# A change to a kernel

A Trainium2 kernel in raw Bass. Each change is traced through the code before it is run; then its result is given, and at the end why.

## The inputs

From the reference program:

~~~python
kernel_name = 'mk_vit_tower_postln_d4_tok_img1024_r4_0de6cd'
~~~

The reference program's inputs, by name, type and shape:

~~~text
x: float32 [32, 3, 96, 96]
L0_tok_W: float32 [256, 768]
L0_tok_b: float32 [256]
L0_tok_cls_token: float32 [1, 1, 256]
L0_tok_pos_embedding: float32 [1, 37, 256]
L0_attn_Wq: float32 [256, 256]
L0_attn_Wk: float32 [256, 256]
L0_attn_Wv: float32 [256, 256]
L0_attn_Wout: float32 [256, 256]
L0_attn_bout: float32 [256]
L0_ffn_Wr: float32 [256, 8]
L0_ffn_Wg: float32 [8, 256, 512]
L0_ffn_Wu: float32 [8, 256, 512]
L0_ffn_Wd: float32 [8, 512, 256]
L1_attn_splat_positions: float32 [64, 256]
L1_attn_splat_log_scales: float32 [64]
L1_attn_splat_amplitudes: float32 [64]
L1_attn_Wv: float32 [256, 256]
L1_attn_Wo: float32 [256, 256]
L1_ffn_w_gate: float32 [16, 256]
L1_ffn_w1_e: float32 [16, 128, 256]
L1_ffn_w3_e: float32 [16, 128, 256]
L1_ffn_w2_e: float32 [16, 256, 128]
L1_ffn_w1_s: float32 [256, 256]
L1_ffn_w3_s: float32 [256, 256]
L1_ffn_w2_s: float32 [256, 256]
L2_attn_Wq: float32 [256, 256]
L2_attn_Wk: float32 [256, 256]
L2_attn_Wv: float32 [256, 256]
L2_attn_Wf1: float32 [256, 32]
L2_attn_Wf2: float32 [32, 512]
L2_attn_Wg1: float32 [256, 32]
L2_attn_Wg2: float32 [32, 256]
L2_attn_Wo: float32 [256, 256]
L2_attn_norm_w: float32 [256]
L2_ffn_w_gate: int32 [768, 256]
L2_ffn_w_up: int32 [768, 256]
L2_ffn_w_down: int32 [256, 768]
L3_attn_Wqkv_w: float32 [768, 256]
L3_attn_Wqkv_b: float32 [768]
L3_attn_conv_w: float32 [256, 256, 3]
L3_attn_conv_b: float32 [256]
L3_attn_out_w: float32 [256, 256]
L3_attn_out_b: float32 [256]
L3_ffn_r1_w: float32 [128, 262]
L3_ffn_r1_b: float32 [128]
L3_ffn_r2_w: float32 [32, 128]
L3_ffn_w_up: float32 [32, 1024, 256]
L3_ffn_w_down: float32 [32, 256, 512]
L3_ffn_a_up: float32 [16, 256, 256]
L3_ffn_a_down: float32 [16, 256, 128]
~~~

## The kernel

This version passes the check below. Parts that the changes do not touch are left out, as marked.

~~~python
from contextlib import ExitStack
import numpy as np
import concourse.bass as bass
from concourse import mybir
F32 = mybir.dt.float32
I32 = mybir.dt.int32
U32 = mybir.dt.uint32
ALU = mybir.AluOpType
ACT = mybir.ActivationFunctionType
AX = mybir.AxisListType.X
LAYERS = 8
P = 128
B = 32
T = 37
SP = 64
D = 256
KD = D // P
NG = 4
GI = B // NG
GN = GI * T
NT = B * T
NP = B // 2
HEADS = 16
HD = 16
CP = T + 2
UNIT = 6 * P
RING = 4 * UNIT
AR = 19600
LEVELS = 6
LN_EPS = 1e-5
FFNS = {"L0": (8, 4), "L1": (18, 1), "L3": (16, 1)}
CONST = {}
def build_constants():
# ... lines 34 to 66 left out
    at = 0
# ... lines 68 to 76 left out
def bcast(ap, at, n):
    dims = list(ap.ap)
    return bass.AP(ap.tensor, ap.offset, dims[:at + 1] + [[0, n]] + dims[at + 1:])
def tower(nc, inp, out, scratch):
    ctx = ExitStack()
    with ctx:
        def sb(name, shape, dt=F32):
            return ctx.enter_context(nc.sbuf_tensor(name, shape, dt))
        def sem(name):
            return ctx.enter_context(nc.semaphore(name))
        hP = sb("hP", [P, KD, B, SP])
# ... lines 88 to 91 left out
        ring = sb("ring", [P, 2, RING])
        cst = sb("cst", [P, CONSTS.shape[1]])
        wA = sb("wA", [P, 6656])
        arena = sb("arena", [P, AR])
        zcol = sb("zcol", [P, 1])
        epscol = sb("epscol", [P, 1])
        PS = ctx.enter_context(nc.psum_tensor("PS", [P, 8, 512], F32))
        def const(name):
            at, n = CONST[name]
            return cst[:, at:at + n]
        ident = const("ident")
# ... lines 103 to 111 left out
        def hpair(k, p):
            return hP[:, k, 2 * p:2 * p + 2, :].rearrange("q a t -> q (a t)")
# ... lines 114 to 120 left out
        dve_step = sem("dve_step")
# ... lines 122 to 132 left out
        def dve_then(ins):
            steps["dve"] += 1
            ins.then_inc(dve_step, 1)
            nc.vector.wait_ge(dve_step, steps["dve"])
# ... lines 137 to 140 left out
        def block_before(eng, n):
            eng.wait_ge(h_ready, NG * (n + 1))
# ... lines 143 to 159 left out
        def ln_dve(layer):
            v = nc.vector
            for g in range(NG):
# ... lines 163 to 165 left out
                v.tensor_tensor(xc[:, :, sl], acc[:, :, sl], bcast(PS[:, g, 0:GN], 0, KD),
                                ALU.subtract).then_inc(xc_ready, 1)
# ... lines 168 to 175 left out
        def ln_act(layer):
            a = nc.scalar
            for g in range(NG):
                n = NG * layer + g + 1
                sl = slice(g * GN, (g + 1) * GN)
                a.wait_ge(xc_ready, n)
                a.activation(acc[:, :, sl], xc[:, :, sl], ACT.Square).then_inc(sq_ready, 1)
            for g in range(NG):
                n = NG * layer + g + 1
                sl = slice(g * GN, (g + 1) * GN)
                a.wait_ge(var_ready, n)
                ins = a.activation(rs[:, sl], PS[:, NG + g, 0:GN], ACT.Ln, bias=epscol[:, 0:1])
            act_then(ins)
# ... lines 189 to 194 stand in the diff
            pool = nc.gpsimd
            pool.memset(hP[:, :, :, :], 0.0).then_inc(pads_zeroed, 1)
            pool.memset(aT[:, :, :, :], 0.0).then_inc(pads_zeroed, 1)
            pool.memset(zcol[:, :], 0.0).then_inc(pads_zeroed, 1)
            pool.memset(epscol[:, :], LN_EPS).then_inc(pads_zeroed, 1)
        def start_engine(eng):
            eng.wait_ge(cst_loaded, 16)
            eng.wait_ge(pads_zeroed, 4)
        GT = GI * (T - 1)
# ... lines 204 to 210 left out
        def tok_sync():
            sp = nc.sync
            sp.dma_start(wA[:, 0:6 * D + 2 * (T + 2)], inp["tok_w"]).then_inc(wA_loaded, 16)
            for g in range(NG):
                sp.dma_start(tok_x[:, g].rearrange("q k n -> q (k n)"), inp["patches"][g]).then_inc(x_loaded[g], 16)
# ... lines 216 to 257 left out
                    ins = v.scalar_tensor_tensor(out=compact(acc[:, c, g * GN:(g + 1) * GN]),
                                                 in0=compact(PS[:, 2 * g + c, 0:GN]), scalar=bias[c],
                                                 in1=hgroup(c, g), op0=ALU.add, op1=ALU.add)
                ins.then_inc(res_ready, 1)
# ... lines 262 to 297 stand in the diff
                        if n >= 4:
                            pe.wait_ge(qk_evac, m * NQK + n - 3)
                        for k in range(KD):
                            mm = pe.matmul(PS[:, n % 4, 0:GN], w[:, k, c * P:(c + 1) * P], hgroup(k, g),
# ... lines 302 to 314 stand in the diff
            for g in range(NG):
                for dst, bias, scale in ((q_s, qbias, 0.25), (k_s, kbias, 1.0)):
                    for c in range(4):
                        a.wait_ge(qk_ready, m * NQK + n + 1)
                        a.activation(dst[:, c, g * GN:(g + 1) * GN], PS[:, n % 4, 0:GN], ACT.Identity,
                                     bias=bias[c], scale=scale).then_inc(qk_evac, 1)
# ... lines 321 to 489 stand in the diff
        a0_wk = w0(1024).rearrange("q (k n) -> q k n", k=2)
        a0_wv = w0(512).rearrange("q (k n) -> q k n", k=2)
        a0_wo = w0(512).rearrange("q (k n) -> q k n", k=2)
        a0_b = w0(2)
        def block0_loads():
            block_before(nc.sync, 0)
            nc.sync.dma_start(wA[:, 0:w0.at], inp["attn0"]).then_inc(wA_loaded, 16)
        def block0_pe():
# ... lines 498 to 501 left out
            project_pe(a0_wo, lambda pe: pe.wait_ge(aT_ready, NP))
# ... lines 503 to 530 left out
        FFN_STEP, FFN_OG, FFN_RING, FFN_CB, FFN_END = {}, {}, {}, {}, {}
# ... lines 532 to 541 left out
        def ffn_loop(eng, n, body, last=None):
# ... lines 543 to 546 left out
        def ffn_sync(n, wait_combine):
            sp = nc.sync
            E, U, w, r = FFN[n]
            S = 2 * NG * U
            def weights(i, s):
                if n > 1 or not isinstance(i, int):
                    before = FFN_STEP[n] if isinstance(i, int) else FFN_STEP[n] + i * S - S + (s + 1) * NG * U
                    sp.wait_ge(ffn_down, before)
                src = inp[w][bass.ds(2 * i + s, 1)].rearrange("a q n -> q (a n)")
                sp.dma_start(ring[:, s, 0:U * UNIT], src).then_inc(ring_full[s], 16)
            def combine(i, s):
                if not isinstance(i, int):
                    sp.wait_ge(ffn_out, FFN_OG[n] + i * 2 * NG - 2 * NG + (s + 1) * NG)
                row = scratch[r, bass.ds(2 * i + s, 1), :]
                sp.dma_start(cb[:, s, :], row.broadcast_to([P, NT])).then_inc(cb_full[s], 16)
            for s in range(2):
                weights(0, s)
            wait_combine(sp)
# ... lines 565 to 570 left out
        def ffn_pe(n, weights_ready=None):
            pe = nc.tensor
            U = FFN[n][1]
            order = ffn_order(n)
            S = len(order)
            def body(i, first):
                base = FFN_STEP[n] + i * S
                ogs = FFN_OG[n] + i * 2 * NG
                def out_product(x, step, ogs):
# ... lines 580 to 583 left out
                    for c in range(KD):
                        at = u * UNIT + 4 * P + c * P
# ... lines 586 to 588 left out
                for x, (s, g, u) in enumerate(order):
# ... lines 590 to 597 left out
                    for b in range(2):
                        for k in range(KD):
                            at = u * UNIT + (2 * b + k) * P
# ... lines 601 to 611 left out
        def ffn_act(n):
            a = nc.scalar
            order = ffn_order(n)
            def body(i, first):
                for x in range(len(order)):
# ... lines 617 to 620 left out
                    a.activation(sg[:, x % 2, :], PS[:, 2 * (x % 2), 0:GN], ACT.Silu).then_inc(ffn_sg, 1)
# ... lines 622 to 627 left out
        def ffn_dve(n):
# ... lines 629 to 631 left out
            S = len(order)
            v.wait_ge(acc_begun, (n + 1) // 2)
            def body(i, first):
# ... lines 635 to 641 left out
                def add_output(s, g, i, peeled):
# ... lines 643 to 647 left out
                    src = PS[:, 4 + 2 * (g % 2):6 + 2 * (g % 2), 0:GN]
                    if r is None:
                        if s:
                            v.wait_ge(ffn_acc, og - 3)
                        v.tensor_tensor(tmp[:, g % 2], src, acc[:, :, sl], ALU.add).then_inc(ffn_out, 1)
# ... lines 653 to 657 left out
                    v.tensor_tensor(tmp[:, g % 2], src, bcast(cb[:, s, sl], 0, KD), ALU.mult).then_inc(ffn_out, 1)
                    v.wait_ge(ffn_out, og + 1)
                    v.tensor_tensor(acc[:, :, sl], acc[:, :, sl], tmp[:, g % 2], ALU.add).then_inc(ffn_acc, 1)
                for x, (s, g, u) in enumerate(order):
                    hidden(x)
                    if u == 0:
                        if x:
                            add_output(*order[x - 1][:2], i, first)
                        elif not first:
                            add_output(1, NG - 1, i - 1, False)
# ... lines 668 to 675 stand in the diff
            v.memset(reset, 1.0).then_inc(dve_step, 1)
            steps["dve"] += 1
            for i in range(R):
# ... lines 679 to 681 left out
            thr = per(m8[:, :, k - 1], E)
# ... lines 683 to 686 left out
            dve_then(v.tensor_reduce(room, gt, AX, ALU.add))
            dve_then(v.tensor_scalar(room, room, -1.0, float(k), ALU.mult, ALU.add))
            dve_then(v.tensor_tensor(pre, pre, per(room, E), ALU.is_le))
# ... lines 690 to 721 left out
        def combine_dve(c, E):
            v = nc.vector
            v.wait_ge(combT_ready, c + 1)
            src = PS[0:E, 0:4, :].rearrange("q b (a t) -> q (b a) t", t=SP)[:, :, 0:T]
            v.tensor_copy(g_T[0:E].rearrange("q (a t) -> q a t", t=T), src).then_inc(combT_copied, 1)
# ... lines 727 to 732 left out
        def block1_sync():
            nc.sync.dma_start(gate_w[:, :], inp["gates"]).then_inc(gate_loaded, 16)
# ... lines 735 to 743 left out
        def block1_act():
# ... lines 745 to 747 left out
            a.activation(tile3(g_e, 8), tile3(g_e, 8), ACT.Exp).then_inc(gate_exp, 1)
            ffn_act(1)
            ln_act(1)
        def block1_dve():
# ... lines 752 to 758 left out
            v.tensor_tensor(e, lg, per(g_m8[:, :, 0], 8), ALU.subtract).then_inc(gate_shifted, 1)
# ... lines 760 to 763 left out
            v.tensor_tensor(c, c, per(g_rec[:, 0:16], 8), ALU.mult).then_inc(comb_ready, 1)
# ... lines 765 to 800 left out
        def block2_sync():
            nc.sync.wait_ge(h_ready, NG * 2)
            nc.sync.dma_start(wA[:, 0:w2.at - D - 2], inp["splat"]).then_inc(wA_loaded, 16)
            nc.sync.dma_start(sp_p[0:S2, :], inp["splat_side"]).then_inc(wA_loaded, 16)
        def block2_pe():
# ... lines 806 to 825 left out
            def turn(p):
                if p >= 2:
                    pe.wait_ge(sp_gt_ready, p - 1)
                pe.transpose(PS[:, p % 2, 0:S2], sp_g[0:S2, 2 * p:2 * p + 2, :].rearrange("q a t -> q (a t)"),
                             ident[0:S2, 0:S2]).then_inc(sp_t_ready, 1)
            def moments(p):
# ... lines 832 to 834 left out
                for i in range(2):
                    rws = slice(i * SP, i * SP + T)
                    mm = pe.matmul(PS[0:S2, 2 + i, 0:D], sp_gt[rws, p % 2, :], sp_v[rws, p, :], start=True, stop=True)
                mm.then_inc(sp_m_ready, 1)
            def outputs(p):
# ... lines 840 to 843 left out
                for i in range(2):
                    g = sp_g[0:S2, 2 * p + i, 0:T]
                    for c in range(KD):
                        at = (2 * c + i) * T
                        pe.matmul(PS[:, 4 + p % 2, at:at + T], sp_m[0:S2, p % 2, i, c * P:(c + 1) * P], g,
                                  start=True, stop=True)
                    at = (4 + i) * T
# ... lines 851 to 862 left out
        def block2_act():
# ... lines 864 to 870 left out
            a.activation(sp_col[0:S2, 0:1], sp_p[0:S2, D:D + 1], ACT.Exp).then_inc(sp_scale_ready, 1)
# ... lines 872 to 957 left out
        def block3_dve():
# ... lines 959 to 962 left out
            E = 16
# ... lines 964 to 1030 left out
        def block4_pe():
# ... lines 1032 to 1056 left out
            def pair(p):
# ... lines 1058 to 1066 left out
                for r in (0, 2, 1, 3):
                    if r % 2:
                        pe.wait_ge(row_tile_done, tile_count["n"] - 1)
                    for i in range(2):
                        for c in range(2):
                            tok = slice((2 * p + i) * T, (2 * p + i + 1) * T)
                            at = ((r % 2) * 2 + c) * T
# ... lines 1074 to 1099 left out
                for lv in range(LV):
# ... lines 1101 to 1105 left out
                    right = gs_L[:, lv % 2, :] if lv < LEVELS else gs_s[:, i4, :]
                    for i in range(2):
                        rws = slice(i * SP, i * SP + T)
# ... lines 1109 to 1118 left out
                for lv in range(LV):
                    if lv < LEVELS:
                        pe.wait_ge(gs_lf2, LEVELS * p + lv + 1)
                        pe.wait_ge(gs_qr, LEVELS * p + lv + 1)
                        left, right = gs_Lf[:, lv % 2], gs_qR[:, lv % 2]
                    else:
                        left, right = gs_sT, gs_qT
# ... lines 1126 to 1135 left out
                for i in range(2):
                    rws = slice(i * SP, i * SP + T)
# ... lines 1138 to 1152 left out
        def block4_act():
# ... lines 1154 to 1211 left out
            for p in range(NP):
                a.wait_ge(gs_ogt, p + 1)
                src = PS[:, p % 6, 0:D].rearrange("q (c i t) -> q c i t", c=2, i=2)
# ... lines 1215 to 1238 left out
        def block4_dve():
# ... lines 1240 to 1247 left out
            for p in range(NP):
# ... lines 1249 to 1258 left out
                def masked(lv):
# ... lines 1260 to 1264 left out
                    src = PS[:, 2:4, 0:4 * T].rearrange("q b (h t) -> q b h t", h=4)
# ... lines 1266 to 1270 left out
                for lv in range(LV):
                    v.wait_ge(gs_p1, LV * p + lv + 1)
                    src = PS[:, lv % 2, :]
                    if lv == 0:
                        v.tensor_tensor(gs_ok, src, gs_E[:, 0, :], ALU.mult).then_inc(gs_okm, 1)
                    elif lv < LEVELS:
                        v.tensor_tensor(gs_t, src, gs_E[:, lv % 2, :], ALU.mult).then_inc(gs_okm, 1)
                        v.wait_ge(gs_okm, LV * p + lv + 1)
                        dve_then(v.tensor_tensor(gs_ok, gs_ok, gs_t, ALU.add))
                    else:
                        v.tensor_tensor(gs_ok, gs_ok, src, ALU.add).then_inc(gs_okm, 1)
# ... lines 1282 to 1289 left out
                v.tensor_tensor(qv, ok, per(gs_col[:, 0:8], M), ALU.subtract).then_inc(gs_sub, 1)
# ... lines 1291 to 1293 left out
                v.tensor_tensor(qv, qv, per(gs_col[:, 16:24], M), ALU.mult).then_inc(gs_qv_ready, 1)
# ... lines 1295 to 1301 left out
                for lv in range(LV):
                    v.wait_ge(gs_p2, LV * p + lv + 1)
                    b = 2 + 2 * (lv % 2)
                    src = PS[:, b:b + 2, 0:4 * T].rearrange("q b (h t) -> q b h t", h=4)
                    m = bcast(bcast(const("lmask")[:, lv * T:(lv + 1) * T], 0, 4), 0, 2)
                    dst = gs_tB if lv else gs_B
                    v.tensor_tensor(dst.rearrange("q (b h) t -> q b h t", b=2), src, m, ALU.mult).then_inc(gs_bm, 1)
# ... lines 1309 to 1335 left out
        def block5_sync():
            nc.sync.wait_ge(ffn_down, FFN_STEP[5])
            for x in range(2):
                nc.sync.dma_start(ring[:, x, 0:QW].bitcast(I32), inp["ffn2"][:, x * QW:(x + 1) * QW]).then_inc(int_loaded, 16)
# ... lines 1340 to 1364 left out
        def block6_sync():
            nc.sync.wait_ge(h_ready, NG * 6)
            nc.sync.dma_start(wA[:, 0:w6.at - D], inp["attn3"]).then_inc(wA_loaded, 16)
            nc.sync.dma_start(a6_vb, inp["v_bias"].broadcast_to([P, D])).then_inc(wA_loaded, 16)
        def block6_pe():
# ... lines 1370 to 1374 left out
            pe.wait_ge(aT_ready, 2 * NP)
            n = 0
            for g in range(NG):
                for c in range(4):
                    if n >= 4:
                        pe.wait_ge(qk_evac, 2 * NQK + n - 3)
# ... lines 1381 to 1388 left out
            project_pe(a6_wo, lambda e: e.wait_ge(aT_ready, 3 * NP))
            ln_pe(6)
        def block6_act():
# ... lines 1392 to 1397 left out
            for n in range(16):
                g, c = n // 4, n % 4
                a.wait_ge(qk_ready, 2 * NQK + n + 1)
# ... lines 1401 to 1415 left out
        E7, CAP = 32, int(1.25 * NT / 32)
# ... lines 1417 to 1420 left out
        w7 = carve(wA, 6656)
# ... lines 1422 to 1427 left out
        X = r7(NTL * D).rearrange("q (i n) -> q i n", i=NTL)
# ... lines 1429 to 1431 left out
        def overlay():
            c = carve(arena, AR)
            c(front)
            return c
# ... lines 1436 to 1448 left out
        G8 = 8 * CAP
        pick = o3(NTL * G8).rearrange("q (i n) -> q i n", i=NTL)
        xe = o3(2 * E7 * CAP).rearrange("q (k n) -> q k n", k=2)
        ye = o3(16 * D).rearrange("q (p n) -> q p n", p=16)
        ex_sg, ex_h = [o3(2 * 4 * CAP).rearrange("q (s n) -> q s n", s=2) for _ in range(2)]
        place, wbc = [o3(2 * GN).rearrange("q (s n) -> q s n", s=2) for _ in range(2)]
        gwT = rs[0:16, :]
        router_dve, router_pe, router_act = sem("router_dve"), sem("router_pe"), sem("router_act")
        ROUTER = {name: n + 1 for names in (
            ("compact", "last_tile_zeroed", "squares", "stats", "stats_copied", "psum_zeroed", "shifted", "scores",
# ... lines 1459 to 1461 left out
        (r_x_ready, r_x_evac, r_h1p, r_h1, r_gw, r_gw_evac, gw_stored, pick_ready, xe_ready, xe_evac, ex_full0,
         ex_full1, ex_up, ex_sg_ready, ex_hid, ex_down, ex_out, pl_ready, wbc_ready, place_ready, sc_ready, sc_added,
         r_sl_used) = [sem("r_" + x) for x in (
             "x_ready", "x_evac", "hidden_ready", "gelu_ready", "group_ready", "group_evac", "group_stored",
# ... lines 1466 to 1475 stand in the diff
            sp.wait_ge(h_ready, NG * 7)
            for x in range(2):
                if x == 0:
                    sp.wait_ge(ffn_down, FFN_STEP[7])
                sp.dma_start(ring[:, x, :], inp["experts"][x]).then_inc(ex_full[x], 16)
            sp.wait_ge(h_ready, NG * 8)
# ... lines 1482 to 1493 stand in the diff
                sp.wait_ge(gw_stored, 16)
                sp.wait_ge(sc_added, NG)
            ffn_sync(7, combined)
        def flat(banks, rows_, n):
            return [(b, min(512, n - 512 * j)) for j, b in enumerate(banks)]
        def block7_pe():
# ... lines 1500 to 1502 left out
            for i, n in TILES:
                if i >= 8:
                    pe.wait_ge(r_x_evac, i - 7)
                for k in range(KD):
                    mm = pe.transpose(PS[0:n, i % 8, k * P:(k + 1) * P], xc[:, k, i * P:i * P + n], ident)
# ... lines 1508 to 1524 left out
            pe.wait_ge(router_dve, ROUTER["scores"])
# ... lines 1526 to 1534 left out
            for i, n in TILES:
                mm = pe.transpose(PS[0:n, 4, i * E7:(i + 1) * E7], slotT[0:E7, i * P:i * P + n], ident[0:E7, 0:E7])
            mm.then_inc(router_pe, 1)
            pe.wait_ge(r_gw_evac, NG)
            for q in range(4):
# ... lines 1540 to 1547 left out
                mm.then_inc(xe_ready, 1)
            pe.wait_ge(xe_evac, 4)
            def down(x, e):
                pe.wait_ge(ex_hid, e + 1)
# ... lines 1552 to 1578 stand in the diff
                def spread(q):
                    n = g * 16 + q
                    if n >= 2:
                        pe.wait_ge(place_ready, n - 1)
                    w = e2[0:E7, q * P:(q + 1) * P]
                    pe.matmul(PS[:, 2 * (q % 2), 0:GN], w, slotT[0:E7, sl], start=True, stop=True)
                    pe.matmul(PS[:, 2 * (q % 2) + 1, 0:GN], w, keptW[0:E7, sl], start=True,
                              stop=True).then_inc(pl_ready, 1)
                spread(0)
                for q in range(16):
# ... lines 1589 to 1593 left out
                    for c in range(KD):
                        mm = pe.matmul(PS[:, 4 + 2 * (g % 2) + c, 0:GN], ye[:, q, c * P:(c + 1) * P],
# ... lines 1596 to 1603 left out
        def block7_act():
            a = nc.scalar
            block_before(a, 7)
            for i, n in TILES:
# ... lines 1608 to 1610 left out
                a.activation(X[0:n, i, :], PS[0:n, i % 8, 0:D], ACT.Copy).then_inc(r_x_evac, 1)
# ... lines 1612 to 1615 left out
                a.activation(h1[:, g * GN:(g + 1) * GN], PS[:, 4 + g, 0:GN], ACT.Gelu, bias=r1b).then_inc(r_h1, 1)
            a.wait_ge(router_dve, ROUTER["shifted"])
            a.activation(small[0], small[0], ACT.Exp).then_inc(router_act, 1)
            for q in range(4):
# ... lines 1620 to 1631 stand in the diff
                if n >= 2:
                    a.wait_ge(place_ready, n - 1)
                a.activation(wbc[:, n % 2, :], PS[:, 2 * (n % 2) + 1, 0:GN], ACT.Copy).then_inc(wbc_ready, 1)
            ffn_act(7)
            ln_act(7)
        def block7_dve():
# ... lines 1638 to 1645 left out
            dve_then(v.tensor_reduce(stat[:, :, 0], X, AX, ALU.add))
# ... lines 1647 to 1674 left out
            v.tensor_tensor(pr, lg, per(c7[:, 0:NTL], E7), ALU.subtract).then_inc(router_dve, 1)
# ... lines 1676 to 1691 left out
            S = lambda x: x[0:E7]
# ... lines 1693 to 1722 left out
            v.tensor_copy(slot[:, 0:NTL - 1, :], PS[:, 4, 0:(NTL - 1) * E7].rearrange("q (i e) -> q i e", e=E7))
            dve_then(v.tensor_copy(slot[0:LASTN, NTL - 1, :], PS[0:LASTN, 4, (NTL - 1) * E7:NTL * E7]))
            v.memset(PS[:, 4, :], 0.0).then_inc(router_dve, 1)
            for q in range(4):
                if q:
                    v.wait_ge(xe_ready, q)
                for i in range(NTL):
                    ins = v.tensor_tensor(pick[:, i, :].rearrange("q (e c) -> q e c", c=CAP), bcast(const("iota"), 0, 8),
                                          per(slot[:, i, q * 8:(q + 1) * 8], CAP), ALU.is_equal)
# ... lines 1732 to 1762 stand in the diff
                    n = g * 16 + q
                    v.wait_ge(wbc_ready, n + 1)
                    if n >= 2:
# ... lines 1766 to 1770 left out
                    v.scalar_tensor_tensor(out=place[:, q % 2, :], in0=PS[:, 2 * (q % 2), 0:GN],
                                           scalar=const("slotno"), in1=wbc[:, q % 2, :], op0=ALU.is_equal,
                                           op1=ALU.mult).then_inc(place_ready, 1)
                v.wait_ge(sc_ready, g + 1)
                sl = slice(g * GN, (g + 1) * GN)
# ... lines 1776 to 1800 left out
        def finish_act():
            for i, n in TILES:
                nc.scalar.wait_ge(turned, i + 2)
                nc.scalar.activation(yout[0:n, i, :], PS[0:n, i % 8, 0:D], ACT.Copy).then_inc(y_ready, 1)
# ... lines 1805 to 1810 left out
        def _(sp):
# ... lines 1812 to 1823 left out
        def _(pool):
# ... lines 1825 to 1829 left out
        def _(pe):
# ... lines 1831 to 1842 left out
        def _(act):
# ... lines 1844 to 1854 left out
        def _(dve):
# ... lines 1856 to 1866 left out
def rows(w):
# ... lines 1868 to 1873 left out
def units(wg, wu, wd):
    e, _, f = wg.shape
# ... lines 1876 to 1880 left out
def lay_out(i):
# ... lines 1882 to 1912 left out
    down = t(i["L3_ffn_w_down"]).reshape(32, 4, P, D).transpose(0, 2, 1, 3).reshape(32, P, -1)
# ... lines 1914 to 1921 left out
def kernel(**inputs):
# ... lines 1923 to 1926 left out
    inp = {k[3:]: nc.dram_tensor(k, v.shape, mybir.dt.from_np(v.dtype), kind="ExternalInput").ap()
# ... lines 1928 to 1933 left out
~~~

## The check

Each version is built for the chip and then run in the instruction-level simulator with its race detector on. The run must end, and the outputs must be finite and agree with the reference within bounds. A version can fail by a data race, a semaphore race, a deadlock, NaN or inf, wrong values, a read of memory that it has not written, or a refusal by the build. The simulator fills memory that was never written with NaN and refuses most reads of bytes that still belong to an earlier tile.

## Change 1, to the kernel above

~~~diff
--- before.py
+++ after.py
@@ -189,6 +189,8 @@
             for g in range(NG):
                 sl = slice(g * GN, (g + 1) * GN)
                 a.activation(rs[:, sl], rs[:, sl], ACT.Exp, scale=-0.5).then_inc(rstd_ready, 1)
+        def per(ap, n):
+            return bass.AP(ap.tensor, ap.offset, list(ap.ap) + [[0, n]])
         def start_sync():
             nc.sync.dma_start(cst[:, :], inp["consts"]).then_inc(cst_loaded, 16)
         def start_pool():
@@ -262,36 +264,33 @@
         ma = carve(arena, AR)
         q_s = ma(4 * NT).rearrange("q (c n) -> q c n", c=4)
         k_s = ma(4 * NT).rearrange("q (c n) -> q c n", c=4)
-        v_s = ma(NP * HEADS * 17).rearrange("q (p h d) -> q p h d", p=NP, h=HEADS)
-        pt_s = ma(2 * 592).rearrange("q (s r n) -> q s r n", s=2, r=4)
-        dg_s = ma(2 * 592).rearrange("q (s r n) -> q s r n", s=2, r=4)
-        sm_s = ma(592).rearrange("q (r n) -> q r n", r=4)
-        st_s = ma(2 * 592).rearrange("q (s r n) -> q s r n", s=2, r=4)
+        v_s = ma((B + 1) * 8 * 17).rearrange("q (s h d) -> q s h d", s=B + 1, h=8)
+        p_s = ma(2 * HEADS * SP).rearrange("q (s h j) -> q s h j", s=2, h=HEADS)
+        pt_s = ma(2 * 8 * 2 * T).rearrange("q (s m i t) -> q s m i t", s=2, m=8, i=2)
         o_s = ma(2 * D).rearrange("q (s n) -> q s n", s=2)
-        mx2_s = ma(32).rearrange("q (s h) -> q s h", s=2)
-        rec_s = ma(16)
+        mx2_s = ma(2 * HEADS).rearrange("q (s h) -> q s h", s=2)
+        rec_s = ma(HEADS)
         qk_evac = sem("qk_evac")
         qk_ready = sem("qk_ready")
         v_ready = sem("v_ready")
         v_evac = sem("v_evac")
-        ones_set = sem("ones_set")
-        psum_set = sem("psum_set")
+        pads_set = sem("pads_set")
         s_ready = sem("s_ready")
-        s_read = sem("s_read")
-        dg_ready = sem("dg_ready")
-        st_ready = sem("st_ready")
-        st_masked = sem("st_masked")
+        shifted = sem("shifted")
+        p_ready = sem("p_ready")
+        turned_ready = sem("turned_ready")
         pt_ready = sem("pt_ready")
         o_ready = sem("o_ready")
         on_ready = sem("on_ready")
         ot_ready = sem("ot_ready")
         aT_ready = sem("aT_ready")
-        NQK = 8 * NG
         row_tile_done = sem("row_tile_done")
         tile_count = {"n": 0}
+        NQK = 8 * NG
+        NV = B + 1
         def heads_pe(m, wq, wk, wv):
             pe = nc.tensor
-            n = 0
+            n, nv = 0, 0
             for g in range(NG):
                 for w in (wq, wk):
                     for c in range(4):
@@ -302,13 +301,20 @@
                                            start=(k == 0), stop=(k == KD - 1))
                         mm.then_inc(qk_ready, 1)
                         n += 1
-                for p in range(4 * g, 4 * g + 4):
-                    if p >= 4:
-                        pe.wait_ge(v_evac, m * NP + p - 3)
+                for _ in range(GI if g < NG - 1 else GI + 1):
+                    if nv >= 4:
+                        pe.wait_ge(v_evac, m * NV + nv - 3)
                     for k in range(KD):
-                        mm = pe.matmul(PS[:, 4 + p % 4, 0:D], hpair(k, p), wv[:, k, :],
-                                       start=(k == 0), stop=(k == KD - 1))
+                        if nv == 0:
+                            left, rws = hP[:, k, 0, :], slice(SP, P)
+                        elif nv == B:
+                            left, rws = hP[:, k, B - 1, :], slice(0, SP)
+                        else:
+                            left, rws = hP[:, k, nv - 1:nv + 1, :].rearrange("q a t -> q (a t)"), slice(0, P)
+                        mm = pe.matmul(PS[rws, 4 + nv % 4, 0:D], left, wv[:, k, :], start=(k == 0),
+                                       stop=(k == KD - 1))
                     mm.then_inc(v_ready, 1)
+                    nv += 1
         def heads_act(m, qbias, kbias):
             a = nc.scalar
             n = 0
@@ -321,169 +327,160 @@
                         n += 1
         def heads_dve(m, vbias):
             v = nc.vector
-            v.memset(v_s[:, :, :, 16:17], 1.0).then_inc(ones_set, 1)
-            for p in range(NP):
-                v.wait_ge(v_ready, m * NP + p + 1)
-                src = PS[:, 4 + p % 4, 0:D].rearrange("q (h d) -> q h d", h=HEADS)
-                if vbias is None:
-                    ins = v.tensor_copy(v_s[:, p, :, 0:16], src)
-                else:
-                    ins = v.tensor_tensor(v_s[:, p, :, 0:16], src, vbias.rearrange("q (h d) -> q h d", h=HEADS),
-                                          ALU.add)
+            v.memset(v_s[:, :, :, 16:17], 1.0)
+            v.memset(p_s[:, :, :, T:SP], 0.0).then_inc(pads_set, 1)
+            for nv in range(NV):
+                v.wait_ge(v_ready, m * NV + nv + 1)
+                for e in range(2):
+                    if (nv, e) in ((0, 0), (B, 1)):
+                        continue
+                    rws = slice(e * SP, (e + 1) * SP)
+                    mine = lambda x: x[rws].rearrange("q (c e r d) -> q c e r d", c=2, e=2, r=4)[:, :, e]
+                    src, dst = mine(PS[:, 4 + nv % 4, 0:D]), v_s[rws, nv, :, 0:16].rearrange("q (c r) d -> q c r d", c=2)
+                    if vbias is None:
+                        ins = v.tensor_copy(dst, src)
+                    else:
+                        ins = v.tensor_tensor(dst, src, mine(vbias), ALU.add)
                 ins.then_inc(v_evac, 1)
         def head(ap, h, img):
             return ap[32 * (h % 4):32 * (h % 4) + HD, h // 4, img * T:(img + 1) * T]
         def attend_pe(a, m):
             pe = nc.tensor
             pe.wait_ge(qk_evac, NQK * (m + 1) + (16 if a == 2 else 0))
-            pe.wait_ge(v_evac, NP * (m + 1))
-            pe.wait_ge(psum_set, a + 1)
-            def head_products(p, bank, left, right, fresh):
+            pe.wait_ge(v_evac, NV * (m + 1))
+            pe.wait_ge(pads_set, m + 1 + a + 1)
+            def scores(p, between=None):
+                n = a * NP + p
+                if p >= 2:
+                    pe.wait_ge(shifted, n - 1)
                 for r in (0, 2, 1, 3):
                     if r % 2:
                         pe.wait_ge(row_tile_done, tile_count["n"] - 1)
                     for i in range(2):
                         for c in range(4):
-                            at = (r % 2) * 148 + c * T
-                            mm = pe.matmul(PS[i * SP:i * SP + T, bank + r // 2, at:at + T],
-                                           head(left, 4 * c + r, 2 * p + i), head(right, 4 * c + r, 2 * p + i),
-                                           start=fresh, stop=True, skip_group_check=True)
-                    if r % 2 == 0:
+                            at = ((r % 2) * 4 + c) * T
+                            mm = pe.matmul(PS[i * SP:i * SP + T, 2 * (p % 2) + r // 2, at:at + T],
+                                           head(q_s, 4 * c + r, 2 * p + i), head(k_s, 4 * c + r, 2 * p + i),
+                                           start=True, stop=True)
+                    if r != 3:
                         mm.then_inc(row_tile_done, 1)
                         tile_count["n"] += 1
-                    if r == 1:
-                        mm.then_inc(row_tile_done, 1)
-                        tile_count["n"] += 1
-                return mm
-            def scores(p):
+                    if r == 2 and between:
+                        between()
+                mm.then_inc(s_ready, 1)
+            def turn_scores(p):
                 n = a * NP + p
-                if p >= 2:
-                    pe.wait_ge(s_read, n - 1)
-                head_products(p, 2 * (p % 2), q_s, k_s, True).then_inc(s_ready, 1)
-            def transposed(p):
-                n = a * NP + p
-                pe.wait_ge(dg_ready, n + 1)
+                pe.wait_ge(p_ready, n + 1)
                 if p:
-                    pe.wait_ge(st_masked if a else pt_ready, (n - NP if a else n))
-                for c in range(2):
-                    pe.matmul(PS[:, 4 + c, 0:8 * T], const("blk"),
-                              dg_s[:, p % 2, 2 * c:2 * c + 2, :].rearrange("q r n -> q (r n)"),
-                              start=True, stop=False, skip_group_check=True)
-                head_products(p, 4, k_s, q_s, False).then_inc(st_ready, 1)
+                    pe.wait_ge(pt_ready, n)
+                for x in range(8):
+                    mm = pe.transpose(PS[:, 4 + x // 4, (x % 4) * P:(x % 4 + 1) * P],
+                                      p_s[:, p % 2, 2 * x:2 * x + 2, :].rearrange("q h j -> q (h j)"), ident)
+                mm.then_inc(turned_ready, 1)
             def values(p):
                 n = a * NP + p
                 pe.wait_ge(pt_ready, n + 1)
                 if p:
                     pe.wait_ge(on_ready, n)
-                for i in range(2):
-                    for h in range(HEADS):
-                        rows = slice(i * SP, i * SP + T)
-                        mm = pe.matmul(PS[rows, 6, h * 17:(h + 1) * 17],
-                                       pt_s[rows, p % 2, h % 4, (h // 4) * T:(h // 4 + 1) * T], v_s[rows, p, h, :],
-                                       start=True, stop=True)
+                    pe.wait_ge(aT_ready, n)
+                for e in range(2):
+                    rows = slice(e * SP, e * SP + T)
+                    for i in range(2):
+                        for c2 in range(2):
+                            for r in range(4):
+                                at = (c2 * 4 + r) * 17
+                                mm = pe.matmul(PS[i * SP:i * SP + T, 6 + e, at:at + 17],
+                                               pt_s[rows, p % 2, 2 * r + c2, i, :],
+                                               v_s[rows, 2 * p + i - e + 1, c2 * 4 + r, :], start=True, stop=True)
                 mm.then_inc(o_ready, 1)
             def turn(p):
                 n = a * NP + p
                 pe.wait_ge(on_ready, n + 1)
-                if p:
-                    pe.wait_ge(aT_ready, n)
                 for c in range(KD):
-                    mm = pe.transpose(PS[:, 7, c * P:(c + 1) * P], o_s[:, p % 2, c * P:(c + 1) * P], ident)
+                    mm = pe.transpose(PS[:, 6, 256 + c * P:256 + (c + 1) * P], o_s[:, p % 2, c * P:(c + 1) * P],
+                                      ident)
                 mm.then_inc(ot_ready, 1)
             scores(0)
+            scores(1)
             for p in range(NP):
-                if p + 1 < NP:
-                    scores(p + 1)
-                if p:
-                    values(p - 1)
-                transposed(p)
-                if p:
-                    turn(p - 1)
-            values(NP - 1)
+                turn_scores(p)
+                before = (lambda: turn(p - 1)) if p else None
+                if p + 2 < NP:
+                    scores(p + 2, before)
+                elif before:
+                    before()
+                values(p)
             turn(NP - 1)
         def attend_dve(a, m):
             v = nc.vector
             v.wait_ge(qk_evac, NQK * (m + 1) + (16 if a == 2 else 0))
-            v.wait_ge(ones_set, m + 1)
-            v.wait_ge(v_evac, NP * (m + 1))
+            v.wait_ge(v_evac, NV * (m + 1))
             v.memset(PS[:, 0:4, :], 1.0)
-            v.memset(PS[:, 6, :], 1.0).then_inc(psum_set, 1)
-            v.wait_ge(psum_set, a + 1)
-            ident2 = const("i2")
-            def maxima(p):
+            v.memset(PS[:, 6:8, :], 1.0).then_inc(pads_set, 1)
+            v.wait_ge(pads_set, m + 1 + a + 1)
+            def shift(p):
                 n = a * NP + p
-                mx_s = mx2_s[:, p % 2]
+                src = PS[:, 2 * (p % 2):2 * (p % 2) + 2, 0:8 * T].rearrange("q b (h j) -> q b h j", h=8)
+                dst = p_s[:, p % 2, :, 0:T]
+                mx = mx2_s[:, p % 2]
                 v.wait_ge(s_ready, n + 1)
-                if n >= 2:
-                    v.wait_ge(dg_ready, n - 1)
-                src = PS[:, 2 * (p % 2):2 * (p % 2) + 2, 0:8 * T].rearrange("q b (h j) -> q b h j", h=8)
+                if p >= 2:
+                    v.wait_ge(shifted, n - 1)
+                    v.wait_ge(turned_ready, n - 1)
                 if a:
-                    v.tensor_tensor(sm_s.rearrange("q (b r) (c j) -> q b (r c) j", b=2, c=4), src,
-                                    bcast(bcast(const("negi"), 0, 8), 0, 2), ALU.add).then_inc(s_read, 1)
-                    v.wait_ge(s_read, n + 1)
-                    dve_then(v.tensor_reduce(mx_s, sm_s.rearrange("q r (c j) -> q (r c) j", c=4), AX, ALU.max))
+                    dve_then(v.tensor_tensor(dst.rearrange("q (b h) j -> q b h j", b=2), src,
+                                             bcast(bcast(const("negi"), 0, 8), 0, 2), ALU.add))
+                    dve_then(v.tensor_reduce(mx, dst, AX, ALU.max))
+                    v.tensor_tensor(dst, dst, per(mx, T), ALU.subtract).then_inc(shifted, 1)
                 else:
-                    ins = v.tensor_reduce(mx_s.rearrange("q (b h) -> q b h", b=2), src, AX, ALU.max)
-                    ins.then_inc(s_read, 1)
-                    v.wait_ge(s_read, n + 1)
-                if p >= 2:
-                    v.wait_ge(st_ready, n - 1)
-                mx = mx_s
-                v.scalar_tensor_tensor(
-                    out=dg_s[:, p % 2].rearrange("q r (c j) -> q (r c) j", c=4),
-                    in0=bass.AP(mx.tensor, mx.offset, list(mx.ap) + [[0, T]]), scalar=-1.0,
-                    in1=bcast(ident2, 0, HEADS), op0=ALU.mult, op1=ALU.mult).then_inc(dg_ready, 1)
-            def mask(p):
-                n = (a - 1) * NP + p
-                v.wait_ge(st_ready, a * NP + p + 1)
-                if p >= 2:
-                    v.wait_ge(pt_ready, a * NP + p - 1)
-                v.tensor_tensor(st_s[:, p % 2].rearrange("q (b r) (c j) -> q b (r c) j", b=2, c=4),
-                                PS[:, 4:6, 0:8 * T].rearrange("q b (h j) -> q b h j", h=8),
-                                bcast(bcast(const("negj"), 0, 8), 0, 2), ALU.add).then_inc(st_masked, 1)
+                    dve_then(v.tensor_reduce(mx.rearrange("q (b h) -> q b h", b=2), src, AX, ALU.max))
+                    v.tensor_tensor(dst.rearrange("q (b h) j -> q b h j", b=2), src,
+                                    per(mx.rearrange("q (b h) -> q b h", b=2), T),
+                                    ALU.subtract).then_inc(shifted, 1)
             def normalize(p):
                 n = a * NP + p
                 v.wait_ge(o_ready, n + 1)
                 if n:
                     v.wait_ge(on_ready, n)
-                o = PS[:, 6, 0:HEADS * 17].rearrange("q (h d) -> q h d", h=HEADS)
-                dve_then(v.reciprocal(rec_s, o[:, :, 16]))
+                o = PS[:, 6:8, 0:8 * 17].rearrange("q e (h d) -> q e h d", h=8)
+                rec = rec_s.rearrange("q (e h) -> q e h", e=2)
+                dve_then(v.reciprocal(rec, o[:, :, :, 16]))
                 if p >= 2:
                     v.wait_ge(ot_ready, n - 1)
-                v.tensor_tensor(o_s[:, p % 2].rearrange("q (h d) -> q h d", h=HEADS), o[:, :, 0:16],
-                                bass.AP(rec_s.tensor, rec_s.offset, list(rec_s.ap) + [[0, 16]]),
-                                ALU.mult).then_inc(on_ready, 1)
-            maxima(0)
+                for e in range(2):
+                    out = o_s[:, p % 2].rearrange("q (c e r d) -> q c e r d", c=2, e=2, r=4)[:, :, e]
+                    ins = v.tensor_tensor(out, o[:, e, :, 0:16].rearrange("q (c r) d -> q c r d", c=2),
+                                          per(rec[:, e].rearrange("q (c r) -> q c r", c=2), 16), ALU.mult)
+                ins.then_inc(on_ready, 1)
+            shift(0)
+            shift(1)
             for p in range(NP):
-                if p + 1 < NP:
-                    maxima(p + 1)
-                if a:
-                    mask(p)
-                if p:
-                    normalize(p - 1)
-            normalize(NP - 1)
+                if p + 2 < NP:
+                    shift(p + 2)
+                normalize(p)
         def attend_act(a):
             s = nc.scalar
+            def exponent(p):
+                s.wait_ge(shifted, a * NP + p + 1)
+                s.activation(p_s[:, p % 2, :, 0:T], p_s[:, p % 2, :, 0:T], ACT.Exp).then_inc(p_ready, 1)
             def evacuate(p):
                 s.wait_ge(ot_ready, a * NP + p + 1)
-                src = PS[:, 7, 0:D].rearrange("q (c i t) -> q c i t", c=2, i=2)
+                src = PS[:, 6, 256:512].rearrange("q (c i t) -> q c i t", c=2, i=2)
                 for c in range(KD):
                     ins = s.activation(aT[:, c, 2 * p:2 * p + 2, 1:T + 1], src[:, c, :, 0:T], ACT.Copy)
                 ins.then_inc(aT_ready, 1)
+            exponent(0)
             for p in range(NP):
                 n = a * NP + p
-                if a:
-                    s.wait_ge(st_masked, n - NP + 1)
-                    src = st_s[:, p % 2].rearrange("q (b r) n -> q b (r n)", b=2)
-                else:
-                    s.wait_ge(st_ready, n + 1)
-                    src = PS[:, 4:6, 0:8 * T]
+                s.wait_ge(turned_ready, n + 1)
                 if p >= 2:
                     s.wait_ge(o_ready, n - 1)
-                dst = pt_s[:, p % 2].rearrange("q (b r) n -> q b (r n)", b=2)
-                s.activation(dst, src, ACT.Exp).then_inc(pt_ready, 1)
+                src = PS[:, 4:6, :].rearrange("q b (m i t) -> q (b m) i t", m=4, i=2)
+                s.activation(pt_s[:, p % 2], src[:, :, :, 0:T], ACT.Copy).then_inc(pt_ready, 1)
                 if p:
                     evacuate(p - 1)
+                if p + 1 < NP:
+                    exponent(p + 1)
             evacuate(NP - 1)
         w0 = carve(wA, 6656)
         a0_wq = w0(1024).rearrange("q (k n) -> q k n", k=2)
@@ -668,8 +665,6 @@
                 body.last = lambda: add_output(1, NG - 1, E // 2 - 1, False)
             ffn_loop(v, n, body)
             body.last()
-        def per(ap, n):
-            return bass.AP(ap.tensor, ap.offset, list(ap.ap) + [[0, n]])
         def choose_dve(vals, R, E, k, sel, work, reset, before=None):
             v = nc.vector
             m8, gt, eq, pre, room = work
@@ -1466,10 +1461,13 @@
              "pick_ready", "gathered", "gather_evac", "expert_loaded0", "expert_loaded1", "expert_up", "expert_gate",
              "expert_hidden", "expert_down", "expert_evac", "place_broadcast", "weight_evac", "place_ready",
              "scatter_ready", "scatter_added", "place_used")]
-        ex_full = [ex_full0, ex_full1]
+        ex_full = [ex_full0, ex_full1, sem("expert_loaded2"), sem("expert_loaded3")]
+        o4 = overlay()
+        ex_w = [ring[:, 0, :], ring[:, 1, :], w7(RING), o4(RING)]
+        NX = 4
         def ex_loop(eng, body):
             body(0, True)
-            with eng.Fori(1, E7 // 2) as i:
+            with eng.Fori(1, E7 // NX) as i:
                 body(i, False)
         def block7_sync():
             sp = nc.sync
@@ -1482,12 +1480,15 @@
             sp.dma_start(wA[:, 0:2 * P + E7 + 1], inp["router"]).then_inc(wA_loaded, 16)
             sp.dma_start(r1s[0:6, :], inp["router_stats"]).then_inc(wA_loaded, 16)
             sp.dma_start(e2[0:E7, :], inp["pairs"]).then_inc(wA_loaded, 16)
+            sp.dma_start(ex_w[2], inp["experts"][2]).then_inc(ex_full[2], 16)
             sp.wait_ge(r_gw_evac, 4)
             sp.dma_start(scratch[2, 0:16, :], gwT).then_inc(gw_stored, 16)
-            with sp.Fori(1, E7 // 2) as i:
-                for x in range(2):
-                    sp.wait_ge(ex_down, 2 * i + x - 1)
-                    sp.dma_start(ring[:, x, :], inp["experts"][bass.ds(2 * i + x, 1)].rearrange(
+            sp.wait_ge(xe_ready, 4)
+            sp.dma_start(ex_w[3], inp["experts"][3]).then_inc(ex_full[3], 16)
+            with sp.Fori(1, E7 // NX) as i:
+                for x in range(NX):
+                    sp.wait_ge(ex_down, NX * i + x + 1 - NX)
+                    sp.dma_start(ex_w[x], inp["experts"][bass.ds(NX * i + x, 1)].rearrange(
                         "a q n -> q (a n)")).then_inc(ex_full[x], 16)
             sp.wait_ge(ex_down, E7)
             def combined(sp):
@@ -1552,27 +1553,27 @@
                 if not isinstance(e, int) or e >= 2:
                     pe.wait_ge(ex_out, e - 1)
                 for j in range(4):
-                    mm = pe.matmul(PS[x * SP:x * SP + CAP, 4, 0:D], ex_h[:, x, j * CAP:(j + 1) * CAP],
-                                   ring[:, x, 2048 + j * D:2048 + (j + 1) * D], start=(j == 0), stop=(j == 3),
+                    mm = pe.matmul(PS[x % 2 * SP:x % 2 * SP + CAP, 4, 0:D], ex_h[:, x % 2, j * CAP:(j + 1) * CAP],
+                                   ex_w[x][:, 2048 + j * D:2048 + (j + 1) * D], start=(j == 0), stop=(j == 3),
                                    skip_group_check=True)
                 mm.then_inc(ex_down, 1)
             def body(i, first):
-                for x in range(2):
-                    e = 2 * i + x
+                for x in range(NX):
+                    e = NX * i + x
                     pe.wait_ge(ex_full[x], 16 * i + 16)
-                    if not first:
+                    if x >= 2 or not first:
                         pe.wait_ge(ex_hid, e - 1)
                     at = pe.snap(e * CAP) if not isinstance(e, int) else e * CAP
                     for j in range(8):
                         for k in range(KD):
-                            mm = pe.matmul(PS[:, 2 * x + j // 4, (j % 4) * CAP:(j % 4 + 1) * CAP],
-                                           ring[:, x, k * 1024 + j * P:k * 1024 + (j + 1) * P],
+                            mm = pe.matmul(PS[:, 2 * (x % 2) + j // 4, (j % 4) * CAP:(j % 4 + 1) * CAP],
+                                           ex_w[x][:, k * 1024 + j * P:k * 1024 + (j + 1) * P],
                                            xe[:, k, bass.ds(at, CAP)], start=(k == 0), stop=(k == 1))
                     mm.then_inc(ex_up, 1)
                     if x or not first:
-                        down(1 - x, e - 1)
+                        down((x - 1) % NX, e - 1)
             ex_loop(pe, body)
-            down(1, E7 - 1)
+            down(NX - 1, E7 - 1)
             pe.wait_ge(ex_out, E7)
             for g in range(NG):
                 sl = slice(g * GN, (g + 1) * GN)
@@ -1620,12 +1621,12 @@
                 a.wait_ge(xe_ready, q + 1)
                 a.activation(xe[:, :, q * G8:(q + 1) * G8], PS[:, 6:8, 0:G8], ACT.Copy).then_inc(xe_evac, 1)
             def body(i, first):
-                for x in range(2):
-                    e = 2 * i + x
+                for x in range(NX):
+                    e = NX * i + x
                     a.wait_ge(ex_up, e + 1)
-                    if not first:
+                    if x >= 2 or not first:
                         a.wait_ge(ex_hid, e - 1)
-                    a.activation(ex_sg[:, x, :], PS[:, 2 * x, 0:4 * CAP], ACT.Silu).then_inc(ex_sg_ready, 1)
+                    a.activation(ex_sg[:, x % 2, :], PS[:, 2 * (x % 2), 0:4 * CAP], ACT.Silu).then_inc(ex_sg_ready, 1)
             ex_loop(a, body)
             for n in range(NG * 16):
                 a.wait_ge(pl_ready, n + 1)
@@ -1732,31 +1733,25 @@
                 ins.then_inc(pick_ready, 1)
             v.wait_ge(router_dve, ROUTER["slots_copied"])
             ffn_begin_dve()
+            ye_flat = ye.rearrange("q p n -> q (p n)")
             def evacuate(x, e):
                 v.wait_ge(ex_down, e + 1)
-                rws = slice(x * SP, (x + 1) * SP)
-                q = e // 2 if isinstance(e, int) else None
-                v.tensor_copy(ye_row(rws, e, x), PS[rws, 4, 0:D]).then_inc(ex_out, 1)
-            def ye_row(rws, e, x):
-                if isinstance(e, int):
-                    return ye[rws, e // 2, :]
-                at = (e - x) * (D // 2)
-                return ye_flat[rws, bass.ds(at, D)]
-            ye_flat = ye.rearrange("q p n -> q (p n)")
+                rws = slice((x % 2) * SP, (x % 2 + 1) * SP)
+                at = (e - x % 2) * (D // 2)
+                dst = ye_flat[rws, at:at + D] if isinstance(e, int) else ye_flat[rws, bass.ds(at, D)]
+                v.tensor_copy(dst, PS[rws, 4, 0:D]).then_inc(ex_out, 1)
             def body(i, first):
-                for x in range(2):
-                    e = 2 * i + x
+                for x in range(NX):
+                    e = NX * i + x
                     v.wait_ge(ex_sg_ready, e + 1)
-                    if not first:
+                    if x >= 2 or not first:
                         v.wait_ge(ex_down, e - 1)
-                    v.tensor_tensor(ex_h[:, x, :], ex_sg[:, x, :], PS[:, 2 * x + 1, 0:4 * CAP],
+                    v.tensor_tensor(ex_h[:, x % 2, :], ex_sg[:, x % 2, :], PS[:, 2 * (x % 2) + 1, 0:4 * CAP],
                                     ALU.mult).then_inc(ex_hid, 1)
-                    if x:
-                        evacuate(0, e - 1)
-                    elif not first:
-                        evacuate(1, e - 1)
+                    if x or not first:
+                        evacuate((x - 1) % NX, e - 1)
             ex_loop(v, body)
-            evacuate(1, E7 - 1)
+            evacuate(NX - 1, E7 - 1)
             v.wait_ge(acc_begun, 4)
             for g in range(NG):
                 for q in range(16):
~~~

### Trace

1. Hunks in the diff's order.
- `per` moves up, with the same body.
- Attention buffers: `v_s` gets B+1=33 slots of 8 heads, `p_s` is new, `pt_s` is reshaped, and `dg_s`, `sm_s`, `st_s` go. Semaphores `pads_set`, `shifted`, `p_ready`, `turned_ready` replace six others.
- `heads_pe`/`heads_dve`: 33 V products in banks 4-7, staggered by one image.
- `attend_*`: scores in banks 0-3, transposes in 4-5, values in 6 and 7, output transpose in bank 6 columns 256:512.
- Block 7: four expert weight slots (`ring` twice, `w7(RING)`, `o4(RING)`), `ex_full[2..3]`, and loops of 4 experts on SP, PE, ACT and DVE.

2. Arena space: 4736+4736+4488+2048+1184+512+32+16 = 17752 words, under 19600. `w7(RING)` adds 3072 words to a 6656-word carve. The printed router load takes 2*128+33=289, and the other `w7` pieces are left out, so that total cannot be formed.

3. Does each V slot hold the right image? `left = hP[:, k, nv-1:nv+1, :]` puts image nv-1 on partitions 0-63 and nv on 64-127. nv=0 writes only 64-127 (image 0), and nv=32 only 0-63 (image 31). `values` reads `v_s[rows, 2 * p + i - e + 1, ...]`. For p=0,i=0, e=0 reads slot 1 low = image 0, and e=1 reads slot 0 high = image 0. For p=15,i=1, e=0 reads slot 32 low = image 31, and e=1 reads slot 31 high = image 31. The two skipped halves are never read. Bank reuse: nv=4 waits `v_evac` 1, and nv=32 waits 29, which covers nv=28. For m=1 the base is 33. Closed.

4. Do the head orders agree? Scores go to bank r//2 at ((r%2)*4+c)*T, so `p_s` index is 4r+c. Transpose x takes 2x and 2x+1, so x=2r+c2 and the output half is e=c%2. `pt_s` index `2 * r + c2` matches. `mine` picks heads 8c'+4e+r, stored at c'*4+r, and `values` reads `c2 * 4 + r`. `head` places head h at column h//4=2c2+e, giving h=8c2+4e+r. The `normalize` output view uses the same c,e,r,d split. All agree.

5. Unwritten bytes? Transposes read all 128 partitions and 64 columns. Columns 37-63 of `p_s` come from `v.memset(p_s[:, :, :, T:SP], 0.0)`. Partitions 37-63 and 101-127 come from PSUM rows set to 1.0 by `v.memset(PS[:, 0:4, :], 1.0)`, which the scores never write. Values leave the same rows in banks 6-7, covered by the `6:8` memset. The later transpose writes only columns 256:512, while values use 0:136. Banks 4-5 are written in full. Finite throughout.

6. `pads_set` counts. Block 0: heads 1, attend 2; the wait is 0+1+0+1=2. Block 6: heads 3, attend(1,1) 4, wait 4; attend(2,1) 5, wait 5. The a=2 use is shown by `16 if a == 2` and by `2 * NQK` in block 6. Only DVE increments it. The first memset has no increment, but the second follows it on the same engine, and the Trainium skill calls the VectorE queue strict FIFO. Closed.

7. Can the a=2 memset of bank 6 meet ACT's last `evacuate` of a=1? DVE waits `qk_evac` to 2*32+16=80. Those 16 evacuations come later on ACT than `evacuate(15)`, and PE starts them after `aT_ready` 2*NP. Ordered.

8. Bank 6 has three users. `turn(p-1)` waits `on_ready` n, so DVE has finished reading p-1. `values(p)` waits `aT_ready` n, so ACT has finished reading that transpose. DVE reads again only after `o_ready` n+1. With p=1: turn(0) needs `on_ready` 1, evacuate(0) gives `aT_ready` 1, values(1) follows. With p=15 the final turn waits `on_ready` n+1. No overlap remains.

9. Row tiles: the Trainium skill says different row tiles must not write one bank together. Values e=0 use bank 6 and e=1 bank 7. For scores, r=1 shares a bank with r=0 and waits the count after r=0; r=3 shares with r=2 and waits the count after r=2. The inserted `turn` is a full-array transpose, which uses every row group. Before values e=0 it is the last writer of bank 6; values(p) waits `aT_ready`, which follows that transpose's completion. Closed. All value products are single start=True writes, so cleared bits lose no partial sum.

10. Deadlock and slot reuse in attention. PE: scores 0,1; transpose 0 needs `p_ready` 1; scores 2 needs `shifted` 1; values 0 needs `pt_ready` 1. ACT: exponent 0, copy 0, exponent 1, copy 1, evacuate 0, exponent 2. DVE: shift 0,1,2, normalize 0. At p=1 turn 0 needs `on_ready` 1, which needs `o_ready` 1, issued earlier by values 0. Middle trip p=7: shift 9 needs `s_ready` 10 (scores 9, before values 7) and `turned_ready` 8; normalize 7 follows, and no cycle forms. `p_s` reuse: shift(p) waits `turned_ready` n-1. `pt_s`: `o_ready` n-1. `o_s`: `ot_ready` n-1. Banks 4-5: `pt_ready` n. `dve_then` guards mask, maximum and reciprocal, so the same-engine stale-read warning in the Trainium skill is met. The `before` lambda is called within its own trip, so p is right.

11. Expert slots. CAP=46, G8=368, `pick`=3680 words at the start of its overlay, if `o3` is `overlay()` like `o4` (that line is left out). `o4(RING)` takes the first 3072, inside `pick`, and leaves `xe` alone. PE is the reader of `pick`; SP loads after `xe_ready` 4, the last gather. Slot 2 loads after `h_ready` NG*8 at a fresh carve position, past earlier `w7` pieces. Other uses of those bytes in left-out lines cannot be judged.

12. Expert counts. SP i=1,x=0 waits `ex_down` 1 (expert 0 done); i=7,x=3 waits 28 (expert 27). PE waits `ex_full[x]` at 16i+16, and each slot has its own semaphore. Expert 2 reuses banks 0-1 after `ex_hid` 1. ACT `ex_sg` reuse waits `ex_hid` e-1, and DVE `ex_h` reuse waits `ex_down` e-1. `down` for e waits `ex_out` e-1, so e=2 waits 1. `x % 2` equals e parity. Evacuation offset: e=3 gives (3-1)*128=256, row 1; e=31 gives 3840, ending at 4096, the size of `ye`. In the loop x=0 evacuates slot 3, e-1=4i-1, offset (4i-2)*128. Bank 4 holds alternate experts in different halves, so the quadrants differ.

13. Expert progress: experts 0-2 need no later load, and slot 3 waits only on gathers that PE issued before its expert loop. The reload of slot 0 waits for `down` of expert 0, issued during x=1. FFN ring loads still follow `ex_down` 32. The loop closes.

14. Operands: DVE takes one PSUM tensor at a time, `mine(vbias)` is the sole SBUF input there, and the patterns have at most four dims. Legal.

15. Nothing found fails. The riskiest new access is the output transpose sharing bank 6 with values, closed by `pe.wait_ge(aT_ready, n)` before the value products. The remaining doubt lies in left-out carves. A pass is forecast.

Verdict before the run: it passes the check (chance of passing: 87 in 100).

### Result

The version passed the check.

## Why change 1 passed

A near version failed with a data race:

~~~text
RaceCondition: Single-core race (core 0)
WRITE(arena) without proper synchronization with prior op WRITE(arena) which is DVE instruction #97, but this WRITE is only synchronized with DVE instructions through #96.
Prior Instruction I-16160 : DVE TensorCopy wait:S[shifted]>=3 out=[dt.float32@arena_set+17736:[[19600, 128], [1, 1]]] in=[dt.float32@arena_set+17704:[[19600, 128], [1, 1]]]  update:S[s_read]++1
Current Instruction I-16162 : DVE Reciprocal wait:S[o_ready]>=1 out=[dt.float32@arena_set+17736:[[19600, 128], [1, 16]]] in=[dt.float32@PS_set+3088:[[4096, 128], [512, 2], [17, 8]]]  update:S[dve_step]++1
~~~

From that version to this one:

~~~diff
--- before.py
+++ after.py
@@ -277,5 +277,4 @@
         pads_set = sem("pads_set")
         s_ready = sem("s_ready")
-        s_read = sem("s_read")
         shifted = sem("shifted")
         p_ready = sem("p_ready")
@@ -354,5 +353,5 @@
                 n = a * NP + p
                 if p >= 2:
-                    pe.wait_ge(s_read, n - 1)
+                    pe.wait_ge(shifted, n - 1)
                 for r in (0, 2, 1, 3):
                     if r % 2:
@@ -430,7 +429,6 @@
                     v.wait_ge(turned_ready, n - 1)
                 if a:
-                    v.tensor_tensor(dst.rearrange("q (b h) j -> q b h j", b=2), src,
-                                    bcast(bcast(const("negi"), 0, 8), 0, 2), ALU.add).then_inc(s_read, 1)
-                    v.wait_ge(s_read, n + 1)
+                    dve_then(v.tensor_tensor(dst.rearrange("q (b h) j -> q b h j", b=2), src,
+                                             bcast(bcast(const("negi"), 0, 8), 0, 2), ALU.add))
                     dve_then(v.tensor_reduce(mx, dst, AX, ALU.max))
                     v.tensor_tensor(dst, dst, per(mx, T), ALU.subtract).then_inc(shifted, 1)
@@ -440,6 +438,4 @@
                                     per(mx.rearrange("q (b h) -> q b h", b=2), T),
                                     ALU.subtract).then_inc(shifted, 1)
-                    v.wait_ge(shifted, n + 1)
-                    v.tensor_copy(rec_s[:, 0:1], mx[:, 0:1]).then_inc(s_read, 1)
             def normalize(p):
                 n = a * NP + p
~~~

The easiest place to break was a small DVE buffer whose two writers sit in different helpers. Here `rec_s` has a single writer, `dve_then(v.reciprocal(rec, o[:, :, :, 16]))`. Its wait orders it before the multiply that reads `rec`. The next `normalize` passes `v.wait_ge(on_ready, n)` before its reciprocal, so that read has finished before the next reciprocal overwrites.

The near version added `v.tensor_copy(rec_s[:, 0:1], mx[:, 0:1]).then_inc(s_read, 1)` with no DVE wait behind it. The carves total 17704 words before `mx2_s` and 17736 before `rec_s`, the two offsets in the message. The wait `shifted>=3` places the copy in `shift(2)`, and `o_ready>=1` places the Reciprocal in `normalize(0)`. Both write word 17736, ordered only by position on the queue. The message states the rule: a DVE write must be synchronised with the earlier DVE write, and this one reached only #96.

Dropping the copy needs another signal that scores were read. `pe.wait_ge(shifted, n - 1)` supplies it. In the first attention the subtract is the last reader of the score banks. In the later ones that reader is the mask add, now in `dve_then` and therefore finished before `shifted` rises.

The trace in hindsight. The forecast was right. Step 10 decided most of it: it noted that `dve_then` guards mask, maximum and reciprocal, and that scores 2 waits `shifted` 1. It did not quote `v.wait_ge(on_ready, n)`, which guards reuse of `rec_s`, and step 15 put the main risk in bank 6 instead. Step 6 rested the first `pads_set` memset on queue order, which the skill page gives as FIFO, not as a completion fence; the checker accepted it, and the chip was not run. Steps 2, 7, 11 and 15 leaned on left-out lines: carves in `wA`, block 6 ACT and `o3`. The pass settles those doubts for the checker only.

To carry over. When a change reuses a scratch buffer or retires a handoff semaphore in a Vector-engine pipeline, list every writer and reader of the buffer across helpers and find the semaphore wait or explicit drain between each overlapping pair that includes a write, same-engine Vector pairs included. Then confirm that the replacement semaphore rises only after the last read it stands for.
